# A change to a kernel

A Trainium2 kernel in raw Bass. Each change is traced through the code before it is run; then its result is given, and at the end why.

## The inputs

From the reference program:

~~~python
kernel_name = 'mk_decoder_preln_d1_seqx_r8_90e990'
~~~

The reference program's inputs, by name, type and shape:

~~~text
x: float32 [1, 1024, 128]
ctx_1024: float32 [1, 6404, 128]
L0_attn_down_w: float32 [128, 64]
L0_attn_down_b: float32 [64]
L0_attn_up_w: float32 [64, 128]
L0_attn_up_b: float32 [128]
L0_attn_norm1_w: float32 [64]
L0_attn_norm2_w: float32 [128]
L0_attn_qkv1_w: float32 [32, 96]
L0_attn_qkv1_b: float32 [96]
L0_attn_proj1_w: float32 [32, 32]
L0_attn_proj1_b: float32 [32]
L0_attn_rpb1: float32 [19, 8]
L0_attn_qkv2_w: float32 [32, 96]
L0_attn_qkv2_b: float32 [96]
L0_attn_proj2_w: float32 [32, 32]
L0_attn_proj2_b: float32 [32]
L0_attn_rpb2: float32 [39, 8]
L0_attn_ffn_w1: float32 [128, 256]
L0_attn_ffn_b1: float32 [256]
L0_attn_ffn_w2: float32 [256, 128]
L0_attn_ffn_b2: float32 [128]
L0_xattn_Wq: float32 [128, 128]
L0_ffn_router_w: float32 [128, 8]
L0_ffn_router_b: float32 [8]
L0_ffn_sw1: float32 [128, 256]
L0_ffn_sb1: float32 [256]
L0_ffn_sw2: float32 [256, 128]
L0_ffn_sb2: float32 [128]
L0_ffn_rw1: float32 [8, 128, 256]
L0_ffn_rb1: float32 [8, 256]
L0_ffn_rw2: float32 [8, 256, 128]
L0_ffn_rb2: float32 [8, 128]
~~~

## The kernel

This version passes the check below. Parts that the changes do not touch are left out, as marked.

~~~python
from contextlib import ExitStack
import concourse.bass as bass
from concourse import mybir
F32 = mybir.dt.float32
F32R = mybir.dt.float32r
BF16 = mybir.dt.bfloat16
ALU = mybir.AluOpType
ACT = mybir.ActivationFunctionType
AX = mybir.AxisListType
P = 128
T = 1024
D = 128
NT = T // P
HALVES = 2
TH = NT // HALVES
CH = T // HALVES
DI = 64
C = DI // 2
HD = 4
HID = 256
NC = HID // P
# ... lines 22 to 27 stand in the diff
    _b["shift"] = _b["w"] // 2
    _b["slots"] = P // _b["groups"]
    _b["nh"] = 8 // _b["groups"]
    _b["cols"] = 3 * HD * _b["nh"]
    _b["chunks"] = -(-_b["w"] // 4)
    _b["first"] = (_b["shift"], _b["shift"] - _b["windows"][0] * _b["w"])
FRONT = -(-max(_b["windows"][0] * _b["w"] - _b["shift"] for _b in BRANCHES) // P)
PARTS = (slice(0, FRONT), slice(FRONT, NT))
BIAS_AT = (BRANCHES[1]["w"] * BRANCHES[1]["nh"] * BRANCHES[1]["w"], 0)
BIAS_SEL = BIAS_AT[0] + BRANCHES[0]["w"] * BRANCHES[0]["nh"] * BRANCHES[0]["w"]
# ... lines 38 to 40 left out
MARGIN = BRANCHES[1]["shift"]
V_N2, V_B1, V_UPB, V_PB, V_N1, V_EB1 = 0, 1, 3, 4, 5, 7
NV = V_EB1 + EX * NC
R_DB, R_B2, R_RB = 0, DI, DI + D
NR = R_RB + E
# ... lines 46 to 51 left out
L_TRI = L_ROUTER + E
L_FFN1 = L_TRI + E * E
L_FFN2 = L_FFN1 + HID
NL = L_FFN2 + HID
def spread(ap, axis, n):
    ap = ap.unsqueeze(axis)
    shape = list(ap.shape)
    shape[axis] = n
    return ap.broadcast_to(shape)
def decoder_layer(nc, x, ctx, first, consts, proj_up, up_w, qkv_w, bias, late, moe_w1, moe_w2,
                  moe_b2, out):
    with ExitStack() as stack:
        def sb(name, shape, dt=F32):
            return stack.enter_context(nc.sbuf_tensor(name, shape, dt))
        def sem(name):
            return stack.enter_context(nc.semaphore(name))
        ps = stack.enter_context(nc.psum_tensor("ps", [P, 8, 512], F32))
        x_sb = sb("x_sb", [P, NT, D])
        first_sb = sb("first_sb", [P, DI + P + P])
        down_sb, ident = first_sb[:, 0:DI + P], first_sb[:, DI + P:DI + 2 * P]
# ... lines 72 to 80 left out
        ffn_w2_sb = late_sb[:, L_FFN2:NL].rearrange("p (c n) -> p c n", c=NC)
        proj_up_sb = sb("proj_up_sb", [C, 2, 2, D])
        projT_sb = proj_up_sb[:, 0]
        up_sb = proj_up_sb[:, 1]
        upb_sb = sb("upb_sb", [DI, D])
        qkvw_sb = sb("qkvw_sb", [C + 1, 2, QKV])
        moe_w1_sb = sb("moe_w1_sb", [P, EX, HID])
        moe_w2_sb = sb("moe_w2_sb", [P, EX, NC, D])
        moe_b2_sb = sb("moe_b2_sb", [EX, D])
        elems = [b["w"] * b["nh"] * b["w"] for b in BRANCHES]
# ... lines 91 to 93 left out
        minus_half = sb("minus_half", [P, NT])
        downc = sb("downc", [P, DI])
        pu = [sb(f"pu{b['w']}", [P, 4, D]) for b in BRANCHES]
        out_bias = sb("out_bias", [P, 1])
        st = sb("st", [P, NT, 6])
        mv = sb("mv", [P, NT, 2])
        rstd0 = sb("rstd0", [P, NT])
        xn = sb("xn", [P, NT, D])
        xs = sb("xs", [P, NT, D])
        xi = sb("xi", [P, NT, DI])
        xi2 = sb("xi2", [P, NT, DI])
        ss = sb("ss", [P, NT])
        rstd1 = sb("rstd1", [P, NT])
        qkv = [[sb(f"qkv{b['w']}_{h}", [P, 3 * HD, b["w"], b["nh"]]) for h in range(2)] for b in BRANCHES]
        prod = [sb(f"prod{b['w']}", [P, HD + 1, n]) for b, n in zip(BRANCHES, elems)]
# ... lines 109 to 114 stand in the diff
        xp = [sb(f"xp_{h}", [P, TH, D]) for h in range(2)]
        ss2 = [sb(f"ss2_{h}", [P, TH]) for h in range(2)]
        rstd2 = [sb(f"rstd2_{h}", [P, TH]) for h in range(2)]
# ... lines 118 to 124 stand in the diff
        rstd3 = [sb(f"rstd3_{h}", [P, TH]) for h in range(2)]
        xl = [sb(f"xl_{h}", [P, TH, D]) for h in range(2)]
        x1T = [sb(f"x1T_{h}", [P, CH]) for h in range(2)]
        kT = sb("kT", [P, T])
        gT = sb("gT", [P, T])
        v_sb = sb("v_sb", [P, NT, D])
        pr = sb("pr", [P, 2, T])
        prT = sb("prT", [P, 2, T])
        nmx = sb("nmx", [P, NT])
        den = sb("den", [P, NT])
        rden = sb("rden", [P, NT])
        xfT = [sb(f"xfT_{h}", [P, CH]) for h in range(2)]
        mv3 = sb("mv3", [P, NT, 2])
        rstd4 = sb("rstd4", [P, NT])
        lg = [sb(f"lg_{h}", [P, TH, E]) for h in range(2)]
        lmx = [sb(f"lmx_{h}", [P, TH]) for h in range(2)]
        lsum = [sb(f"lsum_{h}", [P, TH]) for h in range(2)]
        gt = [sb(f"gt_{h}", [P, TH, E * E]) for h in range(2)]
        eq = [sb(f"eq_{h}", [P, TH, E * E]) for h in range(2)]
        wts = [sb(f"wts_{h}", [P, TH, EX]) for h in range(2)]
        wT = [sb(f"wT_{h}", [EX, CH]) for h in range(2)]
        acc = sb("acc", [P, NT, D])
        x2 = [acc[:, h * TH:(h + 1) * TH, :] for h in range(2)]
        xT_sb = acc[:].rearrange("p t d -> p (t d)")
        pr_cols = pr[:].rearrange("p a n -> p (a n)")
        ctx_sb = pr_cols[:, 0:T + D]
        ctxT_sb, wqT_sb, wqc = ctx_sb[:, 0:T], ctx_sb[:, T:T + D], pr_cols[:, T + D:T + 2 * D]
        winT = [hid[0:C + 1].rearrange("p a c n -> p (a c n)")[:, 0:HALVES * XCOLS],
# ... lines 153 to 177 left out
        cleared = sem("cleared")
# ... lines 179 to 194 left out
        stats0 = sem("stats0")
        rstd0_ready = sem("rstd0_ready")
# ... lines 197 to 201 left out
        xn_ready = sem("xn_ready")
# ... lines 203 to 208 left out
        qk_ps = [sem("qk10_ps"), sem("qk20_ps")]
        wv_ready = [sem("wv10_ready"), sem("wv20_ready")]
        va_ready = [sem("va10_ready"), sem("va20_ready")]
# ... lines 212 to 217 stand in the diff
        xc_ps = [sem("xc10_ps"), sem("xc20_ps")]
        xc20_ready = sem("xc20_ready")
        xc_ready = sem("xc_ready")
# ... lines 221 to 249 left out
        x2_ready = sem("x2_ready")
        stats3 = sem("stats3")
        rstd4_ready = sem("rstd4_ready")
        xf_ready = sem("xf_ready")
        xfT_ps = sem("xfT_ps")
        xfT_ready = sem("xfT_ready")
        lg_ps = sem("lg_ps")
        lg_ready = sem("lg_ready")
        lexp_ready = sem("lexp_ready")
        wts_ready = sem("wts_ready")
# ... lines 260 to 266 stand in the diff
        moe_taken = sem("moe_taken")
        block = stack.enter_context(nc.Block())
        def qkv_bank(b, h):
# ... lines 270 to 273 left out
            return ps[:, 4 * h + 2:4 * h + 4, 0:400]
        def window_out(b, h):
            return ps[:, 4 * h + 1 - b, 0:(HD + 1) * BRANCHES[b]["w"] * BRANCHES[b]["nh"]]
# ... lines 277 to 282 stand in the diff
        def bank(h, n):
            return 4 * h + n
        def pT_parts(t):
# ... lines 286 to 290 left out
        def value_cols(t):
            return ps[:, bank(t // TH, 3), 0:D]
# ... lines 293 to 313 left out
        def _(sp):
            for n, part in enumerate(PARTS):
                sp.dma_start(x_sb[:, part, :], x[:, part, :]).then_inc(ld_x[n], 16)
            sp.dma_start(consts_sb[:], consts).then_inc(ld_vec, 16)
            sp.dma_start(ctx_sb, ctx).then_inc(ld_ctx, 16)
            sp.dma_start(bias_sb, bias).then_inc(ld_bias, 16)
            sp.dma_start(moe_w1_sb[:], moe_w1).then_inc(ld_w1, 16)
            sp.dma_start(late_sb[:], late).then_inc(ld_late, 16)
            sp.dma_start(moe_w2_sb[:], moe_w2).then_inc(ld_moe, 16)
            sp.dma_start(moe_b2_sb[:], moe_b2).then_inc(ld_moe, 16)
# ... lines 324 to 330 stand in the diff
        def _(pool):
            steps = [0]
            def step(ins):
                steps[0] += 1
                ins.then_inc(pool_step, 1)
            def settle():
                pool.wait_ge(pool_step, steps[0])
            step(pool.memset(minus_half[:], -0.5))
            pool.memset(pu[0][:], 0.0).then_inc(cleared, 1)
            pool.memset(pu[1][:], 0.0).then_inc(cleared, 1)
            settle()
            def rstd(dst, src, scale, eps, ready):
                step(pool.tensor_scalar(dst, src, scale, eps, ALU.mult, ALU.add))
                settle()
                pool.tensor_tensor(dst, dst, minus_half[:, 0:dst.shape[1]], ALU.pow).then_inc(ready, 1)
            def rstd0_pow(n):
                pool.wait_ge(stats0, PARTS[n].stop)
                rstd(rstd0[:, PARTS[n]], mv[:, PARTS[n], 1], 1.0, 1e-5, rstd0_ready)
            def xs_begin():
                pool.wait_ge(ld_vec, 16)
# ... lines 351 to 356 stand in the diff
            def w1_low(a):
                pool.wait_ge(w1_high_ready, 1)
                n = EX // W1_CUTS
                e = slice(a * n, (a + 1) * n)
                pool.tensor_tensor(w1_lo[:, e], moe_w1_sb[:, e], w1_hi[:, e].bitcast(F32),
                                   ALU.subtract).then_inc(w1_low_ready, 1)
            def clear():
                pool.memset(ox[1][:], 0.0).then_inc(cleared, 1)
                pool.memset(ox[0][:], 0.0).then_inc(cleared, 1)
                for h in range(HALVES):
                    pool.memset(wts[h][:], 1.0).then_inc(cleared, 1)
            def narrow():
                pool.wait_ge(ld_down, 16)
                pool.tensor_copy(ident16[:], ident).then_inc(casts, 1)
                pool.wait_ge(ld_late, 16)
                pool.tensor_copy(causal16[:], causal_sb).then_inc(casts, 1)
            def rstd2_pow(h):
                pool.wait_ge(ss2_ready, TH * (h + 1))
                rstd(rstd2[h][:], ss2[h][:], 1.0 / D, 1e-6, rstd2_ready)
            def xs_add(h):
                hs = slice(h * TH, (h + 1) * TH)
# ... lines 378 to 380 left out
                pool.tensor_tensor(xs[:, hs, :], xs[:, hs, :], xp[h][:], ALU.add).then_inc(xs_ready, 1)
# ... lines 382 to 386 left out
                rstd(rstd4[:, t:t + 1], mv3[:, t, 1:2], 1.0, 1e-5, rstd4_ready)
            rstd0_pow(0)
            rstd0_pow(1)
# ... lines 390 to 395 stand in the diff
            clear()
            narrow()
            rstd2_pow(0)
# ... lines 399 to 411 left out
        def window_part(b, h):
            a, z = BRANCHES[b]["first"]
            cut = BRANCHES[b]["windows"][0] * BRANCHES[b]["w"] - a
            src = ps[0:C, 2 + 2 * b:4 + 2 * b, :].rearrange("p a n -> p (a n)")
            if h == 0:
                return winT[b][0:C, a:a + cut], src[:, 0:cut]
            return winT[b][0:C, XCOLS + z + cut:XCOLS + z + T], src[:, cut:T]
        @block.scalar
        def _(act):
# ... lines 421 to 424 left out
            def downc_copy():
                act.wait_ge(setup_ps, 1)
                act.activation(downc[:], ps[:, 7, 0:DI], ACT.Copy).then_inc(downc_ready, 1)
            def wqc_copy():
                act.wait_ge(wqc_ps, 1)
                act.activation(wqc, ps[:, 7, DI:DI + P], ACT.Copy).then_inc(wqc_ready, 1)
            def xT_copy(a):
                act.wait_ge(xT_ps, a + 1)
                act.activation(xT_sb[:, a * 512:(a + 1) * 512], ps[:, 2 + a, :], ACT.Copy).then_inc(xT_ready, 1)
            def half_copy():
                act.wait_ge(ld_down, 16)
                act.activation(half_ident[:], ident, ACT.Copy, scale=0.5).then_inc(half_ready, 1)
            def bias_split():
                act.wait_ge(ld_bias, 16)
                act.activation(bias_parts[:], bias_sb, ACT.Copy).then_inc(bias_high, 1)
            def window_cols(b, h):
# ... lines 441 to 443 left out
                dst, src = window_part(b, h)
                act.activation(dst, src, ACT.Copy, scale=cols_sb[0:C, V_N1 + b:V_N1 + b + 1]).then_inc(win_ready[b], 1)
            def qkv_copy(b, h):
                br = BRANCHES[b]
                act.wait_ge(qkv_ps[b], h + 1)
                src = ps[:, qkv_bank(b, h), 0:br["w"] * br["cols"]]
                src = src.rearrange("p (i c h) -> p c i h", i=br["w"], c=3 * HD)
                act.activation(qkv[b][h][:], src, ACT.Copy).then_inc(qkv_act[b], 1)
            def k_copy():
                act.wait_ge(k_ps, 1)
                act.activation(kT[:].rearrange("p (a n) -> p a n", a=2), ps[:, 6:8, :], ACT.Copy).then_inc(k_ready, 1)
            def g_copy():
                act.wait_ge(g_ps, 1)
                act.activation(gT[:].rearrange("p (a n) -> p a n", a=2), ps[:, 6:8, :], ACT.Copy,
                               scale=float(D) ** -0.5).then_inc(g_ready, 1)
            def w1_high():
                act.wait_ge(ld_w1, 16)
                act.activation(w1_hi[:], moe_w1_sb[:], ACT.Copy).then_inc(w1_high_ready, 1)
            def pu_copy():
                act.wait_ge(setup_ps, 2)
                act.wait_ge(cleared, 2)
                for b in range(2):
                    for g in range(4):
                        r = slice(32 * g, 32 * g + 32)
                        act.activation(pu[b][r, g, :], ps[r, 0, 128 * b:128 + 128 * b], ACT.Copy).then_inc(pu_ready, 1)
                act.activation(out_bias[:], ps[:, 0, 256:257], ACT.Identity,
                               bias=cols_sb[:, V_UPB:V_UPB + 1]).then_inc(out_bias_ready, 1)
            def v_copy():
                act.wait_ge(v_ps, 1)
                act.activation(v_sb[:].rearrange("p (a t) d -> p a (t d)", a=2), ps[:, 6:8, :],
                               ACT.Copy).then_inc(v_ready, 1)
# ... lines 475 to 480 stand in the diff
                    act.wait_ge(xc_ps[b], h)
                act.activation(ot[b][:], ps[:, bank(h, 1 - b), 0:ot[b].shape[1]], ACT.Copy).then_inc(ot_ready[b], 1)
            def xc20_copy(h):
                br = BRANCHES[1]
# ... lines 485 to 487 left out
                for a in range(2):
                    src = ps[:, bank(h, 2 + a), :].rearrange("p (i c s) -> p i c s", i=2, s=br["slots"])
                    src = src[:, :, 0:br["chunks"], 0:n]
                    dst = xcT[:, at:at + n * br["w"]].rearrange("p (s c i) -> p i c s", c=br["chunks"], i=4)
                    act.activation(dst[:, 2 * a:2 * a + 2], src, ACT.Identity,
# ... lines 493 to 498 left out
            def hT_copy(h):
                act.wait_ge(hT_ps, h + 1)
                act.activation(hT[h][:], ps[:, bank(h, 3), :], ACT.Copy,
                               scale=cols_sb[:, V_N2:V_N2 + 1]).then_inc(hT_ready, 1)
            def ffn_gelu(h, c):
                act.wait_ge(ffn_h_ps, h * NC + c + 1)
                act.activation(ffn_hid[h][:, c, :], ps[:, bank(h, c), :], ACT.Gelu,
                               bias=cols_sb[:, V_B1 + c:V_B1 + c + 1]).then_inc(ffn_h_ready, 1)
            def x1T_copy(h):
                act.wait_ge(x1T_ps, h + 1)
                act.activation(x1T[h][:], ps[:, bank(h, 3), :], ACT.Copy).then_inc(x1T_ready, 1)
# ... lines 510 to 518 left out
            def pT_copy(t):
                for n, (engine, a, z) in enumerate(pT_parts(t)):
                    if engine == "act":
# ... lines 522 to 526 left out
                        act.activation(prT[:, t % 2, a * P:z * P], ps[:, pT_bank(t, n), 0:(z - a) * P],
                                       ACT.Copy).then_inc(pT_act, 1)
            def xfT_copy(h, n):
# ... lines 530 to 532 left out
                act.activation(xfT[h][:, a * P:z * P], ps[:, at, k * P:(k + z - a) * P],
                               ACT.Copy).then_inc(xfT_ready, 1)
            def xf_high(h, n):
# ... lines 536 to 539 left out
                act.activation(xf_hi[h][:, a * P:z * P], ps[:, at, k * P:(k + z - a) * P],
                               ACT.Copy).then_inc(xf_high_ready, 1)
            def router_exp(h):
                act.wait_ge(lg_ready, h + 1)
# ... lines 544 to 559 stand in the diff
            xT_copy(1)
            half_copy()
            wqc_copy()
# ... lines 563 to 572 left out
            pu_copy()
            window_exp(1, 0)
# ... lines 575 to 581 stand in the diff
            xp_squares(0)
            hT_copy(0)
# ... lines 584 to 590 stand in the diff
            softmax(0)
            softmax(1)
# ... lines 593 to 605 left out
            moe_gelu(0, 0, 1)
            router_exp(0)
# ... lines 608 to 618 stand in the diff
            pT_copy(5)
            softmax(6)
# ... lines 621 to 636 left out
            moe_gelu(0, 8, 1)
            router_exp(1)
# ... lines 639 to 648 stand in the diff
            moe_gelu(1, 4, 1)
            moe_gelu(1, 5, 0)
# ... lines 651 to 658 left out
        def _(dve):
            steps = [0]
            def step(ins):
                steps[0] += 1
                ins.then_inc(dve_step, 1)
            def settle():
                dve.wait_ge(dve_step, steps[0])
            def win_margins(b):
                a, z = BRANCHES[b]["first"]
                cut = BRANCHES[b]["windows"][0] * BRANCHES[b]["w"] - a
# ... lines 669 to 672 left out
            def x_moments(n):
# ... lines 674 to 678 left out
                for t in range(part.start, part.stop):
                    dve.bn_aggr(mv[:, t, :], st[:, t, :]).then_inc(stats0, 1)
            def xi_squares(n):
                part = PARTS[n]
                tiles = part.stop - part.start
                dve.wait_ge(rstd0_ready, n + 1)
                dve.wait_ge(xi_ps, n + 1)
                dve.wait_ge(ld_vec, 16)
                dve.tensor_tensor(xi[:, part, :], ps[:, 1 - n, 0:tiles * DI].rearrange("p (t n) -> p t n", t=tiles),
                                  spread(rstd0[:, part], 2, DI), ALU.mult).then_inc(xi_taken, 1)
                dve.wait_ge(xi_taken, n + 1)
                step(dve.tensor_tensor(xi[:, part, :], xi[:, part, :], spread(rows_sb[:, R_DB:R_DB + DI], 1, tiles),
                                       ALU.add))
                settle()
                step(dve.tensor_tensor(xi2[:, part, :], xi[:, part, :], xi[:, part, :], ALU.mult))
                settle()
                dve.tensor_reduce(ss[:, part], xi2[:, part, :], AX.X, ALU.add).then_inc(ss_ready, 1)
            def xi_norm(n):
# ... lines 697 to 699 left out
                dve.tensor_tensor(xi2[:, part, :], xi[:, part, :], spread(rstd1[:, part], 2, DI),
                                  ALU.mult).then_inc(xin_ready, 1)
            def window_cols20():
                dve.wait_ge(win_clear, 4)
                dve.wait_ge(win_ps[1], 1)
                dst, src = window_part(1, 0)
                dve.tensor_scalar(dst, src, cols_sb[0:C, V_N1 + 1:V_N1 + 2], None, ALU.mult).then_inc(win_ready[1], 1)
            def bias_low():
                dve.wait_ge(bias_high, 1)
# ... lines 709 to 720 stand in the diff
                w, nh = br["w"], br["nh"]
                dve.wait_ge(qkv_act[b], h + 1)
# ... lines 723 to 725 left out
                k = qkv[b][h][:, HD + d]
                product = dve.tensor_tensor(prod[b][:, d, :].rearrange(SHAPE, i=w, h=nh),
                                            spread(q, 1, w), spread(k, 2, w), ALU.mult)
                if qk_parts(h) == HD:
                    product.then_inc(qk_ready[b], 1)
                else:
                    step(product)
            def window_pairs(b, h):
                settle()
                dve.tensor_tensor(prod[b][:, 0:2, :], prod[b][:, 0:2, :], prod[b][:, 2:4, :],
                                  ALU.add).then_inc(qk_ready[b], 1)
            def window_scores(b, h):
                w = BRANCHES[b]["w"]
# ... lines 739 to 741 left out
                top = stat[b][:, 0, :]
                step(dve.tensor_reduce(top, scores.rearrange("p a j r -> p r a j"), AX.XY, ALU.max))
                settle()
                dve.tensor_tensor(rows4, scores, spread(spread(top, 1, w // (b + 1)), 1, b + 1),
                                  ALU.subtract).then_inc(sc_ready[b], 1)
            def window_weighted(b, h, d):
                br = BRANCHES[b]
                w, nh = br["w"], br["nh"]
                if d == 0:
                    dve.wait_ge(exp_ready[b], h + 1)
                v = qkv[b][h][:, 2 * HD + d]
                dve.tensor_tensor(prod[b][:, d, :].rearrange(SHAPE, i=w, h=nh), sc[b].rearrange(SHAPE, i=w, h=nh),
                                  spread(v, 2, w), ALU.mult).then_inc(wv_ready[b], 1)
            def value_add(b, h):
                dve.wait_ge(wv_ready[b], HD * (h + 1))
                n = elems[b] // 2
                dve.tensor_tensor(prod[b][:, :, 0:n], prod[b][:, :, 0:n], prod[b][:, :, n:2 * n],
                                  ALU.add).then_inc(va_ready[b], 1)
            def window_values(b, h):
                br = BRANCHES[b]
                w, nh = br["w"], br["nh"]
                dve.wait_ge(wv_ps[b], h + 1)
# ... lines 764 to 778 stand in the diff
                dve.wait_ge(xc20_ready, 2 * (h + 1))
                n = br["windows"][h]
                at = MARGIN - br["first"][h]
                for a in range(2):
                    chunks = br["chunks"] - a
                    src = ps[:, bank(h, a), :].rearrange("p (i c s) -> p i c s", i=2, s=br["slots"])
                    dst = xcT[:, at:at + (n + 1) * br["w"]]
                    for i in range(2):
                        j = 2 * a + i
                        d = dst[:, j:j + n * br["w"]].rearrange("p (s k) -> p k s", k=br["w"])[:, 0:4 * chunks - 3:4, :]
                        dve.tensor_tensor(d, src[:, i, 0:chunks, 0:n], d, ALU.add).then_inc(xc_ready, 1)
# ... lines 790 to 795 stand in the diff
                dve.wait_ge(rstd2_ready, h + 1)
                dve.tensor_tensor(sq[h][:], xp[h][:], spread(rstd2[h][:], 2, D), ALU.mult).then_inc(h_ready, 1)
            def moments(src, h, stats):
                for t in range(TH):
                    step(dve.bn_stats(st2[h][:, t, :], src[:, t, :]))
# ... lines 801 to 803 left out
            def x1_moments(h):
                dve.wait_ge(ffn_ps, h + 1)
                dve.wait_ge(xs_ready, h + 1)
                dve.tensor_tensor(x1[h][:], ps[:, bank(h, 2), :].rearrange("p (t d) -> p t d", t=TH),
                                  xs[:, h * TH:(h + 1) * TH, :], ALU.add).then_inc(x1_ready, 1)
                dve.wait_ge(x1_ready, h + 1)
                moments(x1[h], h, stats2)
            def row_max(t):
                h = t // TH
                dve.wait_ge(s_ps, t + 1)
                step(dve.tensor_reduce(nmx[:, t:t + 1], score_cols(t), AX.X, ALU.max, negate=True))
                settle()
                dve.wait_ge(rstd3_ready, h + 1)
                dve.tensor_tensor(nmx[:, t:t + 1], nmx[:, t:t + 1], rstd3[h][:, t % TH:t % TH + 1],
                                  ALU.mult).then_inc(max_ready, 1)
# ... lines 819 to 828 left out
            def x2_tile(t):
# ... lines 830 to 834 left out
                dve.scalar_tensor_tensor(x2[h][:, t % TH, :], value_cols(t), rden[:, t:t + 1],
                                         x1[h][:, t % TH, :], ALU.mult, ALU.add).then_inc(x2_ready, 1)
            def x2_moments(t):
                h = t // TH
                dve.wait_ge(x2_ready, t + 1)
# ... lines 840 to 842 left out
            def x2_norm(t):
# ... lines 844 to 846 left out
                dve.tensor_scalar(xl[h][:, t % TH, :], x2[h][:, t % TH, :], mv3[:, t, 0:1], rstd4[:, t:t + 1],
                                  ALU.subtract, ALU.mult).then_inc(xf_ready, 1)
            def xf_low(h, n):
                a, z = XF_PARTS[n]
                dve.wait_ge(xf_high_ready, 2 * h + n + 1)
                dve.wait_ge(xfT_ready, 2 * h + n + 1)
                dve.tensor_tensor(xf_lo[h][:, a * P:z * P], xfT[h][:, a * P:z * P],
                                  xf_hi[h][:, a * P:z * P].bitcast(F32), ALU.subtract).then_inc(xf_low_ready, 1)
            def router_logits(h):
                dve.wait_ge(lg_ps, h + 1)
                logits = ps[:, bank(h, 3), 0:TH * E].rearrange("p (t e) -> p t e", t=TH)
                step(dve.tensor_tensor(lg[h][:], logits, spread(rows_sb[:, R_RB:R_RB + E], 1, TH), ALU.add))
                settle()
                step(dve.tensor_reduce(lmx[h][:], lg[h][:], AX.X, ALU.max))
                settle()
                dve.tensor_tensor(lg[h][:], lg[h][:], spread(lmx[h][:], 2, E), ALU.subtract).then_inc(lg_ready, 1)
            def router(h):
                dve.wait_ge(lexp_ready, h + 1)
                step(dve.tensor_reduce(lsum[h][:], lg[h][:], AX.X, ALU.add))
                settle()
                step(dve.reciprocal(lmx[h][:], lsum[h][:]))
                settle()
                step(dve.tensor_tensor(lg[h][:], lg[h][:], spread(lmx[h][:], 2, E), ALU.mult))
                settle()
                for op, dst in ((ALU.is_gt, gt[h]), (ALU.is_equal, eq[h])):
                    step(dve.tensor_tensor(dst[:].rearrange("p t (e f) -> p t e f", e=E), spread(lg[h][:], 2, E),
                                           spread(lg[h][:], 3, E), op))
                settle()
                step(dve.tensor_tensor(eq[h][:], eq[h][:], spread(tri_sb, 1, TH), ALU.mult))
                settle()
                step(dve.tensor_tensor(gt[h][:], gt[h][:], eq[h][:], ALU.add))
# ... lines 878 to 900 stand in the diff
            x_moments(0)
            x_moments(1)
# ... lines 903 to 911 left out
            window_product(1, 0, 3)
            window_product(0, 0, 0)
# ... lines 914 to 920 stand in the diff
            window_weighted(0, 0, 1)
            window_weighted(0, 0, 2)
# ... lines 923 to 980 left out
            xf_low(0, 1)
            x1_moments(1)
# ... lines 983 to 994 stand in the diff
            row_max(6)
            moe_add(0, 3)
# ... lines 997 to 1000 left out
            moe_add(0, 4)
# ... lines 1002 to 1006 left out
            moe_add(0, 5)
            moe_add(0, 6)
# ... lines 1009 to 1013 left out
            xf_low(1, 1)
            router_logits(1)
# ... lines 1016 to 1025 stand in the diff
            moe_add(1, 6)
            moe_add(1, 7)
            moe_add(1, 8)
        @block.tensor
        def _(pe):
            def mm(dst, lhs, rhs, start=True, stop=True):
                return pe.matmul(dst, lhs, rhs, start=start, stop=stop)
            def idle_columns(n):
                pe.wait_ge(cleared, 1)
                zeros = pu[0][:].rearrange("p i d -> p (i d)")
                for _ in range(n):
                    mm(ps[:, 6, :], zeros[:, 0:P], zeros)
            def centre():
                pe.wait_ge(ld_down, 16)
                mm(ps[:, 7, 0:DI], down_sb[:, DI:DI + P], down_sb[:, 0:DI]).then_inc(setup_ps, 1)
            def query_centre():
# ... lines 1042 to 1044 left out
                mm(ps[:, 7, DI:DI + P], wqT_sb, down_sb[:, DI:DI + P]).then_inc(wqc_ps, 1)
            def x_columns(a):
                pe.wait_ge(ld_down, 16)
                pe.wait_ge(ld_x[a], 16)
                for t in range(4 * a, 4 * a + 4):
                    last = pe.transpose(ps[:, 2 + a, (t % 4) * P:(t % 4 + 1) * P], x_sb[:, t, :], ident)
# ... lines 1051 to 1097 left out
            def proj_up():
# ... lines 1099 to 1103 left out
                mm(ps[:, 0, 256:257], upb_sb[:], cols_sb[0:DI, V_PB:V_PB + 1]).then_inc(setup_ps, 1)
            def qk_sum(b, h, n):
# ... lines 1106 to 1113 left out
                pe.wait_ge(qk_ready[b], n + 1 if h == 0 else HD + 1)
                src = prod[b][:, n, :]
# ... lines 1116 to 1127 left out
            def value_sum(b, h, part=0, parts=1):
# ... lines 1129 to 1135 left out
                else:
                    pe.wait_ge(wv_ready[b], HD * (h + 1))
                src = prod[b][:].rearrange("p d (j r) -> p d j r", j=BRANCHES[b]["w"])
                dst = window_out(b, h).rearrange("p (d r) -> p d r", d=HD + 1)
# ... lines 1140 to 1148 left out
            def out_columns(b, h):
                br = BRANCHES[b]
                pe.wait_ge(ox_ready[b], br["groups"] * (h + 1))
# ... lines 1152 to 1158 left out
                last.then_inc(ot_ps[b], 1)
# ... lines 1160 to 1182 left out
            def ffn_hidden(h, c):
                pe.wait_ge(hT_ready, h + 1)
                mm(ps[:, bank(h, c), :], ffn_w1_sb[:, c * P:(c + 1) * P], hT[h][:]).then_inc(ffn_h_ps, 1)
            def ffn_output(h):
                pe.wait_ge(xp_ready, h + 1)
                pe.wait_ge(ffn_h_ready, NC * (h + 1))
# ... lines 1189 to 1198 left out
            def scores(t, a=0):
                h = t // TH
                if t % TH == 0:
                    pe.wait_ge(x1T_ready, h + 1)
                    pe.wait_ge(ffn_h_ready, NC * (h + 1))
# ... lines 1204 to 1215 left out
                dst = ps[:, score_at(t, a) // 512, at:at + n]
# ... lines 1217 to 1227 left out
            def p_columns(t, n):
# ... lines 1229 to 1233 left out
                for k in range(a, z):
                    last = pe.transpose(ps[:, pT_bank(t, n), (k - a) * P:(k - a + 1) * P],
                                        pr[:, t % 2, key_at(t, k):key_at(t, k) + P], ident)
                last.then_inc(pT_ps, 1)
            def values(t):
# ... lines 1239 to 1241 left out
                if t % TH:
                    pe.wait_ge(x2_ready, t)
                for k in range(t + 1):
                    last = mm(value_cols(t), prT[:, t % 2, k * P:(k + 1) * P], v_sb[:, k, :],
                              start=(k == 0), stop=(k == t))
                last.then_inc(pv_ps, 1)
            def xf_columns(t):
                pe.wait_ge(xf_ready, t + 1)
                if t == 0:
                    pe.wait_ge(p_ready, TH - 1)
                elif t == TH:
                    columns_copied(NT - 1, 0)
                elif t % TH == TH - 1:
                    columns_copied(t, len(pT_parts(t)))
                at, n = xf_place(t)
                pe.transpose(ps[:, at, n * P:(n + 1) * P], xl[t // TH][:, t % TH, :], ident).then_inc(xfT_ps, 1)
            def router_logits(h):
                pe.wait_ge(xfT_ready, 2 * (h + 1))
                pe.wait_ge(ld_late, 16)
                for t in range(TH):
# ... lines 1262 to 1277 stand in the diff
                if e == 0:
                    pe.wait_ge(xf_high_ready, 2 * (h + 1))
                    pe.wait_ge(xfT_ready, 2 * (h + 1))
# ... lines 1281 to 1283 left out
                else:
                    pe.wait_ge(moe_h_ready, NC * (k - 1) + c + 1)
                cols = slice(c * P, (c + 1) * P)
                mm(ps[:, c, :], w1_hi[:, e, cols], xf_hi[h][:], stop=False)
                mm(ps[:, c, :], w1_lo[:, e, cols], xf_hi[h][:], start=False, stop=False)
                if e == 0:
# ... lines 1290 to 1307 stand in the diff
            x_columns(0)
            x_columns(1)
            xi_rows(0)
# ... lines 1311 to 1363 left out
            values(0)
# ... lines 1365 to 1367 left out
            values(1)
            p_columns(3, 0)
            values(2)
            values(3)
# ... lines 1372 to 1383 left out
            hidden(0, 1, 1)
            x1_columns(1)
            hidden(0, 2, 0)
# ... lines 1387 to 1401 stand in the diff
            p_columns(5, 0)
            scores(6, 0)
            scores(6, 1)
            p_columns(5, 1)
            output(0, 3)
            values(5)
# ... lines 1408 to 1414 left out
            values(6)
# ... lines 1416 to 1421 left out
            values(7)
# ... lines 1423 to 1433 left out
            output(0, 7)
            hidden(1, 0, 0)
            output(0, 8)
# ... lines 1437 to 1449 stand in the diff
            hidden(1, 4, 1)
            output(1, 3)
            hidden(1, 5, 0)
# ... lines 1453 to 1464 left out
def kernel(**inputs):
    import numpy as np
    import concourse.bacc as bacc
    from concourse.bass_utils import run_bass_kernel_spmd
    a = {n: np.asarray(v) for n, v in inputs.items()}
    f = np.float32
    def attn(name):
        return a["L0_attn_" + name]
    def moe(name):
        return a["L0_ffn_" + name]
    def grouped(n, groups):
        w = np.concatenate([attn(f"qkv{n}_w"), attn(f"qkv{n}_b")[None]], 0)
        return w.reshape(C + 1, 3, groups, -1, HD).transpose(0, 2, 1, 4, 3).reshape(C + 1, QKV)
    bias = np.zeros((BIAS_ROWS, BIAS_COLS), f)
    for b, (n, br) in enumerate(zip((1, 2), BRANCHES)):
        w, g, nh = br["w"], br["groups"], br["nh"]
        at, sel = BIAS_AT[b], BIAS_SEL + b * P
        i = np.arange(w)
        r = attn(f"rpb{n}")[i[:, None] - i[None, :] + w - 1]
        r = r.reshape(w, w, g, nh).transpose(2, 1, 0, 3).reshape(g, -1)
        apart = (i[:, None] < br["shift"]) != (i[None, :] < br["shift"])
        bias[BIAS_MASK, at:at + r.shape[1]] = np.where(np.repeat(apart[:, :, None], nh, 2), f(-100), f(0)).reshape(-1)
        for k in (0, BIAS_LOW):
            bias[k:k + g, at:at + r.shape[1]] = r
            bias[k:k + g, sel:sel + P] = np.arange(P) // br["slots"] == np.arange(g)[:, None]
        bias[BIAS_MASK, sel:sel + P] = np.arange(P) % br["slots"] == 0
    cols = np.zeros((P, NV), f)
    cols[:, V_N2] = attn("norm2_w")
    cols[:, V_B1:V_B1 + NC] = attn("ffn_b1").reshape(NC, P).T
# ... lines 1494 to 1507 stand in the diff
        "first": np.concatenate([attn("down_w"), (np.eye(P) - 1.0 / P).astype(f), np.eye(P, dtype=f)], 1),
        "consts": np.concatenate([np.tile(rows, (P, 1)), cols], 1),
        "proj_up": np.stack([np.stack([np.tile(attn(f"proj{n}_w").T, (1, 4)) for n in (1, 2)], 1),
                             attn("up_w").reshape(2, C, D).transpose(1, 0, 2)], 1),
        "up_w": attn("up_w"),
        "qkv_w": np.stack([grouped(n, br["groups"]) for n, br in zip((1, 2), BRANCHES)], 1),
# ... lines 1514 to 1522 stand in the diff
    args = {n: nc.dram_tensor("in_" + n, v.shape, F32, kind="ExternalInput").ap() for n, v in arrays.items()}
    out = nc.dram_tensor("out", (1, T, D), F32, kind="ExternalOutput").ap()
    decoder_layer(nc, out=out, **args)
    r = run_bass_kernel_spmd(nc, [{"in_" + n: v for n, v in arrays.items()}], core_ids=[0])
    return r.results[0]["out"]
~~~

## The check

Each version is built for the chip and then run in the instruction-level simulator with its race detector on. The run must end, and the outputs must be finite and agree with the reference within bounds. A version can fail by a data race, a semaphore race, a deadlock, NaN or inf, wrong values, a read of memory that it has not written, or a refusal by the build. The simulator fills memory that was never written with NaN and refuses most reads of bytes that still belong to an earlier tile. The race detector takes semaphore waits and drains, with what follows from them, as order. Queue order serves between TensorE's matmuls and transposes, except in the row-tile case below; on another engine it does not order a compute instruction's write after an earlier compute instruction's read, whatever the distance. It also counts as data races, when nothing orders them, two engines on one PSUM bank and 32-partition quadrant, reads included; two matmuls from different row tiles of one tiling mode into one bank and quadrant; and two Pool instructions in which different Q7 cores both read or both write the same 16 partitions, the cores being counted from each operand's start partition. A wait on an engine's compute instruction covers its earlier compute instructions. Most reads of SBUF or PSUM bytes last written under another tensor's name are refused, padding included.

## Change 1, to the kernel above

~~~diff
--- before.py
+++ after.py
@@ -22,6 +22,7 @@
 E = 8
 EX = E + 1
 QKV = 3 * C
+DEEP = 3
 MASKED = -(2.0 ** 100)
 BRANCHES = (dict(w=10, groups=2, windows=(52, 51)), dict(w=20, groups=4, windows=(27, 25)))
 for _b in BRANCHES:
@@ -109,6 +110,7 @@
         half_ident = sb("half_ident", [P, P])
         sc = [prod[b][:, HD, :] for b in range(2)]
         stat = [sb(f"stat{b['w']}", [P, 2, b["w"] * b["nh"]]) for b in BRANCHES]
+        vn = [sb(f"vn{b['w']}", [P, b["w"] * b["nh"] * HD]) for b in BRANCHES]
         ox = [sb(f"ox{b['w']}", [P, 4 * b["chunks"], C]) for b in BRANCHES]
         ot = [sb(f"ot{b['w']}", [P, b["chunks"] * b["slots"]]) for b in BRANCHES]
         xcT = sb("xcT", [P, 1100])
@@ -118,7 +120,7 @@
         ffn_hids = sb("ffn_hids", [P, 2, NC, CH])
         ffn_hid = [ffn_hids[:, h] for h in range(2)]
         bias_sb = ffn_hids[0:BIAS_ROWS].rearrange("p a c n -> p (a c n)")[:, 0:BIAS_COLS]
-        hid = sb("hid", [P, 2, NC, CH])
+        hid = sb("hid", [P, DEEP, NC, CH])
         x1 = [sb(f"x1_{h}", [P, TH, D]) for h in range(2)]
         st2 = [sb(f"st2_{h}", [P, TH, 6]) for h in range(2)]
         mv2 = [sb(f"mv2_{h}", [P, TH, 2]) for h in range(2)]
@@ -212,6 +214,7 @@
         wv_ps = [sem("wv10_ps"), sem("wv20_ps")]
         sc_ready = [sem("sc10_ready"), sem("sc20_ready")]
         exp_ready = [sem("exp10_ready"), sem("exp20_ready")]
+        vn_ready = [sem("vn10_ready"), sem("vn20_ready")]
         ox_ready = [sem("ox10_ready"), sem("ox20_ready")]
         ot_ps = [sem("ot10_ps"), sem("ot20_ps")]
         ot_ready = [sem("ot10_ready"), sem("ot20_ready")]
@@ -260,7 +263,6 @@
         wT_ps = sem("wT_ps")
         wT_ready = sem("wT_ready")
         b2_ps = sem("b2_ps")
-        acc_start = sem("acc_start")
         moe_h_ps = sem("moe_h_ps")
         moe_h_ready = sem("moe_h_ready")
         moe_ps = sem("moe_ps")
@@ -277,6 +279,12 @@
         def qk_parts(h):
             return HD if h == 0 else 2
         W1_CUTS = 3
+        SLOTS = EX + 1
+        BIAS_SLOT = 3
+        def slot(h, e):
+            return h * SLOTS + e + (e >= BIAS_SLOT)
+        def slot_bank(n):
+            return 2 + n % 2
         XF_PARTS = ((0, 3), (3, 4))
         def halved(b, h):
             return b == 1 or h == 1
@@ -324,7 +332,7 @@
             out_v = out.rearrange("o (t p) d -> (o p) t d", p=P)
             for h in range(HALVES):
                 for t in range(TH):
-                    sp.wait_ge(moe_taken, (h * EX + EX - 1) * TH + t + 1)
+                    sp.wait_ge(moe_taken, slot(h, EX - 1) * TH + t + 1)
                     sp.dma_start(out_v[:, h * TH + t, :], acc[:, h * TH + t, :]).then_inc(stored, 16)
             sp.wait_ge(stored, 16 * NT)
         @block.gpsimd
@@ -351,6 +359,11 @@
                 for n in range(2):
                     pool.wait_ge(ld_x[n], 16)
                 step(pool.tensor_tensor(xs[:], x_sb[:], spread(rows_sb[:, R_B2:R_B2 + D], 1, NT), ALU.add))
+            def xn_tiles():
+                pool.wait_ge(rstd0_ready, 2)
+                for t in range(NT):
+                    pool.tensor_scalar(xn[:, t, :], x_sb[:, t, :], mv[:, t, 0:1], rstd0[:, t:t + 1],
+                                       ALU.subtract, ALU.mult).then_inc(xn_ready, 1)
             def rstd1_pow(n):
                 pool.wait_ge(ss_ready, n + 1)
                 rstd(rstd1[:, PARTS[n]], ss[:, PARTS[n]], 1.0 / DI, 1e-6, rstd1_ready)
@@ -390,6 +403,7 @@
             xs_begin()
             rstd1_pow(0)
             rstd1_pow(1)
+            xn_tiles()
             w1_low(0)
             w1_low(1)
             w1_low(2)
@@ -475,6 +489,17 @@
             def window_exp(b, h):
                 act.wait_ge(sc_ready[b], h + 1)
                 act.activation(sc[b], sc[b], ACT.Exp).then_inc(exp_ready[b], 1)
+            def ox_copy(b, h):
+                br = BRANCHES[b]
+                w, n = br["w"], br["nh"] * HD
+                act.wait_ge(vn_ready[b], h + 1)
+                act.wait_ge(cleared, 4)
+                if h:
+                    act.wait_ge(ot_ps[b], h)
+                for g in range(br["groups"]):
+                    r = slice(g * br["slots"], (g + 1) * br["slots"])
+                    act.activation(ox[b][r, 0:w, g * n:(g + 1) * n], vn[b][r].rearrange("p (i c) -> p i c", c=n),
+                                   ACT.Copy).then_inc(ox_ready[b], 1)
             def ot_copy(b, h):
                 act.wait_ge(ot_ps[b], h + 1)
                 if h:
@@ -544,16 +569,16 @@
                 act.activation(lg[h][:], lg[h][:], ACT.Exp).then_inc(lexp_ready, 1)
             def wT_copy(h):
                 act.wait_ge(wT_ps, h + 1)
-                act.activation(wT[h][:], ps[0:EX, bank(h, 2), :], ACT.Copy).then_inc(wT_ready, 1)
+                act.activation(wT[h][:], ps[0:EX, slot_bank(h * SLOTS + BIAS_SLOT), :], ACT.Copy).then_inc(wT_ready, 1)
             def moe_gelu(h, e, c):
                 k = h * EX + e
                 act.wait_ge(moe_h_ps, k * NC + c + 1)
-                if k >= 2:
-                    act.wait_ge(moe_ps, k - 1)
+                if k >= DEEP:
+                    act.wait_ge(moe_ps, k - DEEP + 1)
                 else:
                     act.wait_ge(qkv_ps[0], HALVES)
                 i = V_EB1 + e * NC + c
-                act.activation(hid[:, k % 2, c, :], ps[:, c, :], ACT.Gelu,
+                act.activation(hid[:, k % DEEP, c, :], ps[:, c, :], ACT.Gelu,
                                bias=cols_sb[:, i:i + 1]).then_inc(moe_h_ready, 1)
             downc_copy()
             xT_copy(0)
@@ -575,7 +600,9 @@
             window_exp(0, 0)
             qkv_copy(0, 1)
             qkv_copy(1, 1)
+            ox_copy(0, 0)
             ot_copy(0, 0)
+            ox_copy(1, 0)
             ot_copy(1, 0)
             xc20_copy(0)
             window_exp(0, 1)
@@ -584,7 +611,9 @@
             window_exp(1, 1)
             ffn_gelu(0, 0)
             ffn_gelu(0, 1)
+            ox_copy(0, 1)
             ot_copy(0, 1)
+            ox_copy(1, 1)
             ot_copy(1, 1)
             x1T_copy(0)
             xc20_copy(1)
@@ -608,11 +637,11 @@
             moe_gelu(0, 1, 0)
             x1T_copy(1)
             moe_gelu(0, 1, 1)
-            wT_copy(0)
             softmax(4)
             moe_gelu(0, 2, 0)
             moe_gelu(0, 2, 1)
             pT_copy(4)
+            wT_copy(0)
             softmax(5)
             moe_gelu(0, 3, 0)
             moe_gelu(0, 3, 1)
@@ -639,10 +668,10 @@
             moe_gelu(1, 0, 0)
             moe_gelu(1, 0, 1)
             moe_gelu(1, 1, 0)
-            wT_copy(1)
             moe_gelu(1, 1, 1)
             moe_gelu(1, 2, 0)
             moe_gelu(1, 2, 1)
+            wT_copy(1)
             moe_gelu(1, 3, 0)
             moe_gelu(1, 3, 1)
             moe_gelu(1, 4, 0)
@@ -709,12 +738,6 @@
                 low = slice(BIAS_LOW, BIAS_MASK)
                 dve.tensor_tensor(bias_parts[low, 0:BIAS_SEL], bias_sb[low, 0:BIAS_SEL],
                                   bias_parts[low, 0:BIAS_SEL].bitcast(F32), ALU.subtract).then_inc(bias_ready, 1)
-            def xn_tiles():
-                dve.wait_ge(rstd0_ready, 2)
-                dve.wait_ge(stats0, NT)
-                for t in range(NT):
-                    step(dve.tensor_scalar(xn[:, t, :], x_sb[:, t, :], mv[:, t, 0:1], rstd0[:, t:t + 1],
-                                           ALU.subtract, ALU.mult))
             SHAPE = "p (j i h) -> p j i h"
             def window_product(b, h, d):
                 br = BRANCHES[b]
@@ -764,15 +787,10 @@
                 values = window_out(b, h).rearrange("p (d r) -> p d r", d=HD + 1)
                 step(dve.reciprocal(stat[b][:, 1, :], values[:, HD, :]))
                 settle()
-                dve.wait_ge(cleared, 4)
                 if h:
-                    dve.wait_ge(ot_ps[b], h)
-                for g in range(br["groups"]):
-                    r = slice(g * br["slots"], (g + 1) * br["slots"])
-                    dst = ox[b][r, 0:w, g * HD * nh:(g + 1) * HD * nh].rearrange("p i (h d) -> p d i h", d=HD)
-                    src = values[r, 0:HD].rearrange("p d (i h) -> p d i h", h=nh)
-                    rec = spread(stat[b][r, 1, :].rearrange("p (i h) -> p i h", h=nh), 1, HD)
-                    dve.tensor_tensor(dst, src, rec, ALU.mult).then_inc(ox_ready[b], 1)
+                    dve.wait_ge(ox_ready[b], br["groups"] * h)
+                dve.tensor_tensor(vn[b][:].rearrange("p (r d) -> p d r", d=HD), values[:, 0:HD],
+                                  spread(stat[b][:, 1, :], 1, HD), ALU.mult).then_inc(vn_ready[b], 1)
             def xc_add(h):
                 br = BRANCHES[0]
                 dve.wait_ge(xc_ps[0], h + 1)
@@ -790,6 +808,7 @@
             def xp_add(h):
                 hs = slice(h * TH, (h + 1) * TH)
                 dve.wait_ge(xc_tok_ps, h + 1)
+                dve.wait_ge(xn_ready, TH * (h + 1))
                 dve.tensor_tensor(xp[h][:], ps[:, bank(h, 2), :].rearrange("p (t d) -> p t d", t=TH), xn[:, hs, :],
                                   ALU.add).then_inc(xp_ready, 1)
             def xp_norm(h):
@@ -878,23 +897,29 @@
                 settle()
                 step(dve.tensor_reduce(eq[h][:, :, 0:E], gt[h][:].rearrange("p t (e f) -> p t e f", e=E), AX.X, ALU.add))
                 settle()
-                dve.scalar_tensor_tensor(wts[h][:, :, 0:E], eq[h][:, :, 0:E], 2.0, lg[h][:], ALU.is_lt, ALU.mult)\
+                dve.scalar_tensor_tensor(wts[h][:, :, 1:EX], eq[h][:, :, 0:E], 2.0, lg[h][:], ALU.is_lt, ALU.mult)\
                    .then_inc(wts_ready, 1)
-            def acc_begin(h):
+            def shared_add(h):
+                dve.wait_ge(xf_ready, TH * (h + 1))
+                dve.wait_ge(x2_ready, TH * (h + 1))
+                dve.wait_ge(moe_ps, h * EX + 1)
+                dve.tensor_tensor(x2[h], ps[:, slot_bank(slot(h, 0)), :].rearrange("p (t d) -> p t d", t=TH), x2[h],
+                                  ALU.add).then_inc(moe_taken, TH)
+            def bias_add(h):
+                n = h * SLOTS + BIAS_SLOT
                 dve.wait_ge(b2_ps, h + 1)
-                dve.wait_ge(xf_ready, TH * (h + 1))
-                dve.tensor_tensor(x2[h], ps[:, bank(h, 3), :].rearrange("p (t d) -> p t d", t=TH), x2[h], ALU.add).then_inc(acc_start, 1)
+                dve.wait_ge(moe_taken, n * TH)
+                dve.tensor_tensor(x2[h], ps[:, slot_bank(n), :].rearrange("p (t d) -> p t d", t=TH), x2[h],
+                                  ALU.add).then_inc(moe_taken, TH)
             def moe_add(h, e):
-                k = h * EX + e
-                if e == 0:
+                n = slot(h, e)
+                if e == 1:
                     dve.wait_ge(wts_ready, h + 1)
-                    dve.wait_ge(acc_start, h + 1)
-                else:
-                    dve.wait_ge(moe_taken, k * TH)
-                dve.wait_ge(moe_ps, k + 1)
+                dve.wait_ge(moe_taken, n * TH)
+                dve.wait_ge(moe_ps, h * EX + e + 1)
                 for t in range(TH):
                     g = h * TH + t
-                    dve.scalar_tensor_tensor(acc[:, g, :], ps[:, 2 + k % 2, t * D:(t + 1) * D], wts[h][:, t, e:e + 1],
+                    dve.scalar_tensor_tensor(acc[:, g, :], ps[:, slot_bank(n), t * D:(t + 1) * D], wts[h][:, t, e:e + 1],
                                              acc[:, g, :], ALU.mult, ALU.add).then_inc(moe_taken, 1)
             win_margins(1)
             win_margins(0)
@@ -914,7 +939,6 @@
             window_product(0, 0, 1)
             window_product(0, 0, 2)
             window_product(0, 0, 3)
-            xn_tiles()
             window_scores(1, 0)
             window_scores(0, 0)
             window_weighted(0, 0, 0)
@@ -983,12 +1007,12 @@
             router_logits(0)
             router(0)
             row_max(4)
-            acc_begin(0)
-            moe_add(0, 0)
+            shared_add(0)
             pT_copy(4)
             moe_add(0, 1)
             row_max(5)
             moe_add(0, 2)
+            bias_add(0)
             x2_tile(4)
             x2_moments(4)
             pT_copy(5)
@@ -1016,10 +1040,10 @@
             moe_add(0, 7)
             router(1)
             moe_add(0, 8)
-            acc_begin(1)
-            moe_add(1, 0)
+            shared_add(1)
             moe_add(1, 1)
             moe_add(1, 2)
+            bias_add(1)
             moe_add(1, 3)
             moe_add(1, 4)
             moe_add(1, 5)
@@ -1262,16 +1286,18 @@
                     last = mm(ps[:, bank(h, 3), t * E:(t + 1) * E], xfT[h][:, t * P:(t + 1) * P], router_sb)
                 last.then_inc(lg_ps, 1)
             def weight_rows(h):
+                n = h * SLOTS + BIAS_SLOT
                 pe.wait_ge(wts_ready, h + 1)
-                pe.wait_ge(xfT_ready, 2 * (h + 1))
+                pe.wait_ge(moe_taken, (n - 1) * TH)
                 for t in range(TH):
-                    last = pe.transpose(ps[0:EX, bank(h, 2), t * P:(t + 1) * P], wts[h][:, t, :], ident)
+                    last = pe.transpose(ps[0:EX, slot_bank(n), t * P:(t + 1) * P], wts[h][:, t, :], ident)
                 last.then_inc(wT_ps, 1)
             def expert_bias(h):
                 pe.wait_ge(wT_ready, h + 1)
                 pe.wait_ge(ld_moe, 32)
                 for t in range(TH):
-                    last = mm(ps[:, bank(h, 3), t * D:(t + 1) * D], wT[h][:, t * P:(t + 1) * P], moe_b2_sb[:])
+                    last = mm(ps[:, slot_bank(h * SLOTS + BIAS_SLOT), t * D:(t + 1) * D], wT[h][:, t * P:(t + 1) * P],
+                              moe_b2_sb[:])
                 last.then_inc(b2_ps, 1)
             def hidden(h, e, c):
                 k = h * EX + e
@@ -1290,18 +1316,18 @@
                     pe.wait_ge(xf_low_ready, 2 * (h + 1))
                 mm(ps[:, c, :], w1_hi[:, e, cols], xf_lo[h][:], start=False).then_inc(moe_h_ps, 1)
             def output(h, e):
-                k = h * EX + e
+                k, n = h * EX + e, slot(h, e)
                 pe.wait_ge(moe_h_ready, NC * (k + 1))
-                if k == 0:
-                    pe.wait_ge(wT_ready, 1)
+                if n == 0:
+                    pe.wait_ge(xfT_ready, 2)
                     pe.wait_ge(ld_moe, 32)
-                elif k == 1:
-                    pe.wait_ge(acc_start, 1)
+                elif n == 1:
+                    pe.wait_ge(lg_ready, 1)
                 else:
-                    pe.wait_ge(moe_taken, TH * (k - 1))
+                    pe.wait_ge(moe_taken, TH * (n - 1))
                 for t in range(TH):
                     for c in range(NC):
-                        last = mm(ps[:, 2 + k % 2, t * D:(t + 1) * D], hid[:, k % 2, c, t * P:(t + 1) * P],
+                        last = mm(ps[:, slot_bank(n), t * D:(t + 1) * D], hid[:, k % DEEP, c, t * P:(t + 1) * P],
                                   moe_w2_sb[:, e, c, :], start=(c == 0), stop=(c == NC - 1))
                 last.then_inc(moe_ps, 1)
             centre()
@@ -1387,15 +1413,15 @@
             scores(4, 0)
             scores(4, 1)
             scores(5, 0)
-            weight_rows(0)
             hidden(0, 2, 1)
-            expert_bias(0)
             output(0, 0)
             p_columns(4, 0)
             output(0, 1)
             p_columns(4, 1)
             scores(5, 1)
             output(0, 2)
+            weight_rows(0)
+            expert_bias(0)
             values(4)
             hidden(0, 3, 0)
             hidden(0, 3, 1)
@@ -1437,13 +1463,13 @@
             hidden(1, 0, 1)
             hidden(1, 1, 0)
             output(1, 0)
-            weight_rows(1)
             hidden(1, 1, 1)
             hidden(1, 2, 0)
-            expert_bias(1)
             hidden(1, 2, 1)
             output(1, 1)
             output(1, 2)
+            weight_rows(1)
+            expert_bias(1)
             hidden(1, 3, 0)
             hidden(1, 3, 1)
             hidden(1, 4, 0)
@@ -1494,14 +1520,14 @@
     cols[:, V_UPB] = attn("up_b")
     cols[:DI, V_PB] = np.concatenate([attn("proj1_b"), attn("proj2_b")])
     cols[:C, V_N1:V_N1 + 2] = attn("norm1_w").reshape(2, C).T
-    b1 = np.concatenate([moe("rb1"), moe("sb1")[None]], 0)
+    b1 = np.concatenate([moe("sb1")[None], moe("rb1")], 0)
     cols[:, V_EB1:] = b1.reshape(EX * NC, P).T
     rows = np.concatenate([attn("down_b"), attn("ffn_b2"), moe("router_b")])
     slot = np.arange(P)
     fold = np.concatenate([slot[:, None] % br["slots"] == np.arange(br["slots"]) for br in BRANCHES], 1).astype(f)
     tri = np.tile(np.tril(np.ones((E, E), f), -1).reshape(1, -1), (P, 1))
     causal = np.triu(np.full((P, P), MASKED, f), 1)
-    w2 = np.concatenate([moe("rw2"), moe("sw2")[None]], 0)
+    w2 = np.concatenate([moe("sw2")[None], moe("rw2")], 0)
     arrays = {
         "x": a["x"][0].reshape(NT, P, D).transpose(1, 0, 2),
         "ctx": np.concatenate([a["ctx_1024"][0, :T].T, a["L0_xattn_Wq"].T], 1),
@@ -1514,9 +1540,9 @@
         "bias": bias,
         "late": np.concatenate([fold, causal, moe("router_w"), tri, attn("ffn_w1"),
                                 attn("ffn_w2").reshape(NC, P, D).transpose(1, 0, 2).reshape(P, -1)], 1),
-        "moe_w1": np.concatenate([moe("rw1"), moe("sw1")[None]], 0).transpose(1, 0, 2),
+        "moe_w1": np.concatenate([moe("sw1")[None], moe("rw1")], 0).transpose(1, 0, 2),
         "moe_w2": w2.reshape(EX, NC, P, D).transpose(2, 0, 1, 3),
-        "moe_b2": np.concatenate([moe("rb2"), moe("sb2")[None]], 0),
+        "moe_b2": np.concatenate([moe("sb2")[None], moe("rb2")], 0),
     }
     arrays = {n: np.ascontiguousarray(v) for n, v in arrays.items()}
     nc = bacc.Bacc("TRN2", target_bir_lowering=False, num_devices=1)
~~~

### Trace

1. Hunks in order.
   - `DEEP = 3`; new SBUF `vn`; `hid` goes from 2 to 3 slots; `vn_ready` is added and `acc_start` removed.
   - `slot` and `slot_bank` number the MoE outputs; the SP store waits use `slot`.
   - `xn_tiles` moves from DVE to Pool and signals `xn_ready`.
   - ACT gains `ox_copy`; `wT_copy` moves in bank and queue place; `moe_gelu` uses `DEEP`.
   - `window_values` writes `vn` in one instruction; `xp_add` waits `xn_ready`.
   - The router writes `wts` columns 1 to 8; `shared_add` and `bias_add` replace `acc_begin`; `moe_add` is renumbered.
   - PE `weight_rows`, `expert_bias` and `output` change banks, waits and places.
   - The host puts the shared expert first in b1, w1, w2 and b2.

2. Pool `xn_tiles`. It reads `x_sb`, `mv` and `rstd0`. `xs_begin` earlier waits on both `ld_x`. `rstd0_pow` waits `stats0` up to `PARTS[1].stop` = 8, so all of `mv` is written. The new `rstd0_ready` wait of 2 covers Pool's own pow writes. Both scalars are fp32 `[P, 1]`, all in SBUF, and every operand starts at partition 0, so each core keeps its own partitions. `xn_ready` reaches 8; `xp_add(0)` waits 4 and `xp_add(1)` waits 8, matching tiles 0–3 and 4–7. The printed code shows no other increment of `xn_ready`. The DVE removal drops only counted steps and its own waits.

3. Layout of `vn`. The view `"p (r d) -> p d r"` puts value (i, h, d) at (i·nh + h)·4 + d. For b=0, w=10 and nh=4, giving 160 floats; `ox_copy` uses n=16 and two groups at partitions 0 and 64, columns 0–15 and 16–31. For b=1, nh=2, n=8 and four groups start at 0, 32, 64, 96. This is the old `(h d)` column order, all 160 elements are written first, and the DVE product has only one PSUM input. The layout agrees.

4. Do `vn`, `ox` and `stat` have their orders? `vn_ready` 1 then 2 precedes each ACT read. DVE at h=1 waits `ox_ready` ≥ 2 or 4, so ACT has finished with `vn`. ACT waits `cleared` ≥ 4, the fourth memset in Pool's order (`pu` 0, `pu` 1, `ox` 1, `ox` 0), and `ot_ps[b]` ≥ 1 before overwriting `ox`. `out_columns` writes the bank that `window_out` occupies; its `ox_ready` wait now follows ACT, which follows the DVE read.
   The reciprocal for h=1 overwrites `stat` row 1 before the `ox_ready` wait. Is the earlier read closed? `wv_ps[b]` ≥ 2 follows the h=1 weighting, which needs `window_exp(b, 1)`, placed on ACT after `ox_copy(1, 0)` and hence after both h=0 products. That closes it.

5. Can ACT's new waits lock? `cleared` 4 needs Pool past `w1_low`, thus `w1_high` on ACT. The old `ot_copy(0, 0)` already depended on `cleared` 4 through DVE and PE, and only `ox_copy(0, 0)` is inserted directly before it, so that edge adds no cycle.
   For b=1, `ox_copy(1, 0)` stands behind `ot_copy(0, 0)`, so PE must issue `out_columns(0, 0)` before `out_columns(1, 0)`. Likewise `ox_copy(0, 1)` stands behind `ffn_gelu(0, 1)`. The PE lines for those calls are left out; DVE's first weighting is branch 0 and ACT's copies are in that order, but neither point proves the PE order. No printed cycle appears.

6. Slot arithmetic. `SLOTS` = 10. Half 0: experts 0, 1, 2 take slots 0–2, bias slot 3, experts 3–8 slots 4–9. Half 1 runs 10–19. Each slot raises `moe_taken` by 4, ending at 80. SP waits 37–40 for half 0 and 77–80 for half 1. `slot(1, 8)` = 19, so 19·4+4 = 80 is reached. DVE is strict FIFO per the Trainium skill's PSUM page, so `shared_add(1)` cannot fill in for `moe_add(0, 8)`. The increments of four on a compute instruction are less usual: the Trainium skill's overview says compute semaphores step by 1. The printed code does not show the builder refusing another count, so this stays a residual doubt.

7. PSUM banks. Slot 0 is bank 2: `output(0, 0)` waits `xfT_ready` 2, with `hidden(0, 0, …)` having waited `xf_high_ready` 2. The old weight transpose used bank 2 behind the same copy wait. Slot 1 is bank 3: `lg_ready` ≥ 1 follows the DVE read of the logits. Slot 2 waits 4, slot 4 waits 12, slot 5 waits 16: always the previous tenant of that bank. `weight_rows(0)` in bank 3 waits 8, after slot 1; ACT reads it, then `expert_bias` waits `wT_ready`. In half 1, slot 10 waits 36, `weight_rows(1)` waits 48, and slot 19 waits 72. No bank overlap.

8. Deadlock in half 0. PE issues `output(0, 0)`, `p_columns(4, 0)`, `output(0, 1)`, `p_columns(4, 1)`, `scores(5, 1)`, `output(0, 2)`, then `weight_rows(0)`. DVE's `shared_add` needs output 0 and yields 4; its pT copy needs the p columns, issued before; `moe_add(0, 1)` yields 8 and releases `weight_rows`. `row_max(5)` needs `scores(5, 1)`, also earlier. ACT does gelu for expert 2 without waiting on outputs, then `pT_copy(4)`, then `wT_copy(0)`. `bias_add` then yields 16. Half 1: `shared_add(1)` gives 44, `moe_add(1, 1)` 48, releasing `weight_rows(1)`; gelu k=11 waits `moe_ps` 9, already issued. No cycle.

9. `hid`. Gelu k=3 waits `moe_ps` 1 before slot 0; k=9 waits 7; k=17 waits 15, output 14, also slot 2. `winT[0]` holds the front of `hid`, covered by `qkv_ps[0]` for k below 3. The third slot is written by gelu before `output` reads it.

10. Accumulation. `shared_add` waits `xf_ready` and `x2_ready` before updating `x2`; later adds wait all previous slots. `wts` column 0 stays 1.0 for the shared bias; columns 1–8 match the reordered weights. DVE lost a `cleared` wait, yet the memsets precede `rstd2_pow` on Pool, and `xp_norm` waits `rstd2_ready`.

11. Space grows by 640 + 640 + 4096 = 5376 bytes per partition. The total cannot be formed because several allocations are left out.

12. The printed changes close. The riskiest new access is the weight transpose and bias product sharing bank 3 with expert outputs; `pe.wait_ge(moe_taken, (n - 1) * TH)` closes it. Residual doubts are the unseen PE order around `out_columns`, SBUF space and the step of four. The forecast is a pass.

Verdict before the run: it passes the check (chance of passing: 75 in 100).

### Result

The version passed the check.

## Why change 1 passed

A near version deadlocked:

~~~text
DeadlockException: Deadlock detected!
simulate(): machine quiescent with 14 timeline(s) still parked — deadlock:
  Core 0: PE waits for ACT, ACT waits for PE.
  Core 0: PE is stuck at I-1650 (EventSemaphore, just before kernel.py:1259): p_ready (Sem198) is 4 and must be >= 5. ACT I-353 (Activation, kernel.py:541) would add 1, but comes 3 instructions after I-350, where ACT is stuck; 3 more instructions would add to it.
  Core 0: ACT is stuck at I-350 (Activation, kernel.py:572): wT_ps (Sem213) is 0 and must be >= 1. PE I-1689 (Matmult, kernel.py:1293) would add 1, but comes 33 instr
~~~

From that version to this one:

~~~diff
--- before.py
+++ after.py
@@ -638,9 +638,9 @@
             x1T_copy(1)
             moe_gelu(0, 1, 1)
-            wT_copy(0)
             softmax(4)
             moe_gelu(0, 2, 0)
             moe_gelu(0, 2, 1)
             pT_copy(4)
+            wT_copy(0)
             softmax(5)
             moe_gelu(0, 3, 0)
@@ -669,8 +669,8 @@
             moe_gelu(1, 0, 1)
             moe_gelu(1, 1, 0)
-            wT_copy(1)
             moe_gelu(1, 1, 1)
             moe_gelu(1, 2, 0)
             moe_gelu(1, 2, 1)
+            wT_copy(1)
             moe_gelu(1, 3, 0)
             moe_gelu(1, 3, 1)
~~~

The riskiest point is where ACT takes the weight transpose. Change 1 moves `weight_rows(0)` on PE behind `p_columns(4, 0)`, `output(0, 0)` through `output(0, 2)` and `scores(5, 1)`. ACT must supply what those wait for from it before it blocks on `act.wait_ge(wT_ps, h + 1)`. The moved `wT_copy(0)` stands after `softmax(4)`, both `moe_gelu(0, 2, …)` and `pT_copy(4)`, so the fifth `p_ready` and six `moe_h_ready` counts arrive first.

The near version kept `wT_copy(0)` before `softmax(4)`. Its message shows the loop: ACT at I-350 with `wT_ps` 0 and needing 1, PE at I-1650 with `p_ready` 4 and needing 5. The missing increment, I-353, follows I-350 on ACT; the transpose, I-1689, follows I-1650 on PE. The message gives no function names, but its line numbers, counted from the hunk headers, do: 572 is the `act.activation` of `wT_copy`, 1293 the transpose in `weight_rows`, and 1259 the transpose in `p_columns`. With `wT_ps` at 0 and `p_ready` needing 5, the calls are `wT_copy(0)` and `p_columns(4, 0)`.

The second move has the same need: `hidden(1, 2, 1)` waits `moe_h_ready` 22, which `moe_gelu(1, 1, 1)` supplies, and it precedes `weight_rows(1)`. With `wT_copy(1)` ahead of that gelu a cycle follows from the code (not run).

The rule, from code and message: before its own blocking wait, each in-order queue must issue what the other needs to reach the increment that this wait awaits.

On a chip. No chip run of this version is shown, and a pass in the simulator leaves that open.

The trace in hindsight. The forecast was right. Step 8 decided it: it walked PE to `weight_rows(0)` and put ACT's `wT_copy(0)` after the gelus and `pT_copy(4)`. It did not name `softmax(4)`, whose `p_ready` was the count the near version lacked, and of ACT's work in half 1 it tested only gelu k=11, whose wait is indeed 9, not `moe_gelu(1, 1, 1)`, which also precedes `wT_copy(1)`. Step 12 named the bank 3 reuse as the riskiest access instead.



Step 5 rested on left-out PE calls to `out_columns`, and step 11 on an unformed space total. The pass settles both for this build and simulator, and also step 6's doubt over the increment of four.

To carry over. When work is moved later in one in-order queue, list everything now ahead of it there, and check that the consumer's queue issues those inputs before its blocking wait on the moved work, in each half of the loop.
